# A change to a kernel

A Trainium2 kernel in raw Bass. Each change is traced through the code before it is run; then its result is given, and at the end why.

## The inputs

The reference program's inputs, by name, type and shape:

~~~text
x: float32 [1, 128, 256]
ctx_1024: float32 [1, 12544, 256]
mask_SxS2_ik0: int32 [128, 12544]
mask_BxSxS2_ff0: float32 [1, 128, 12544]
L0_xattn_W: float32 [256, 512]
L0_xattn_b: float32 [256]
L0_attn_ln_g: float32 [256]
L0_attn_ln_b: float32 [256]
L0_attn_W_qkv: float32 [256, 768]
L0_attn_b_qkv: float32 [768]
L0_attn_W_gate: float32 [256, 256]
L0_attn_b_gate: float32 [256]
L0_attn_W_proj: float32 [256, 256]
L0_attn_b_proj: float32 [256]
L0_ffn_Wg: float32 [8, 256]
L0_ffn_W1: float32 [8, 704, 256]
L0_ffn_W2: float32 [8, 704, 256]
L0_ffn_W3: float32 [8, 256, 704]
L1_xattn_w_sim: float32 [768]
L1_xattn_b_sim: float32 [1]
L1_xattn_W_qv: float32 [1024, 256]
L1_xattn_b_qv: float32 [256]
L1_attn_Wk: float32 [256, 256]
L1_attn_Wq: float32 [256, 256]
L1_attn_Wv: float32 [256, 256]
L1_attn_Wu: float32 [256, 256]
L1_attn_kln_w: float32 [16]
L1_attn_kln_b: float32 [16]
L1_attn_qln_w: float32 [16]
L1_attn_qln_b: float32 [16]
L1_ffn_ln_gamma: float32 [256]
L1_ffn_ln_beta: float32 [256]
L1_ffn_fc1_q: int32 [256, 1024]
L1_ffn_fc1_scales: float32 [2, 1024]
L1_ffn_fc1_bias: float32 [1024]
L1_ffn_fc2_q: int32 [1024, 256]
L1_ffn_fc2_scales: float32 [8, 256]
L1_ffn_fc2_bias: float32 [256]
L2_xattn_Wq: float32 [256, 256]
L2_xattn_bq: float32 [256]
L2_xattn_Wk: float32 [256, 256]
L2_xattn_bk: float32 [256]
L2_xattn_Wv: float32 [256, 256]
L2_xattn_bv: float32 [256]
L2_xattn_Wo: float32 [256, 256]
L2_xattn_bo: float32 [256]
L2_attn_Wq: float32 [256, 256]
L2_attn_Wk: float32 [256, 256]
L2_attn_Wv: float32 [256, 256]
L2_attn_Wo: float32 [256, 256]
L2_ffn_gate_w: float32 [8, 256]
L2_ffn_expert_bias: float32 [8]
L2_ffn_w_up: float32 [8, 1024, 256]
L2_ffn_w_down: float32 [8, 256, 1024]
L3_xattn_Wq: float32 [256, 256]
L3_xattn_Wk: float32 [256, 256]
L3_xattn_Wv: float32 [256, 256]
L3_xattn_Wo: float32 [256, 256]
L3_attn_q: float32 [256]
L3_attn_k: float32 [256]
L3_attn_log_decay: float32 [16]
L3_attn_norm_weight: float32 [256]
L3_attn_o_w: float32 [256, 256]
L3_ffn_gate_w: float32 [8, 256]
L3_ffn_wi_gate: float32 [8, 1024, 256]
L3_ffn_wi_up: float32 [8, 1024, 256]
L3_ffn_wo: float32 [8, 256, 1024]
~~~

## The kernel

This version passes the check below. Parts that the changes do not touch are left out, as marked.

~~~python
from contextlib import ExitStack
import numpy as np
import concourse.bass as bass
import concourse.mybir as mybir
F32 = mybir.dt.float32
F32R = mybir.dt.float32r
I32 = mybir.dt.int32
ALU = mybir.AluOpType
ACT = mybir.ActivationFunctionType
X = mybir.AxisListType.X
P = 128
D = 256
KD = D // P
H = 16
DH = D // H
HH = H // KD
NP = H // 2
NK = 12544
TK = 128
HC = 896
CH = 2 * HC
NC = NK // CH
TC = CH // TK
TH = HC // TK
BANK = 512
E = 8
BIG = 3.0e38
MASKED = 1.0e30
CAPACITY = int(P / E * 1.25)
SLOTS = P // 2
assert 2 * CAPACITY <= SLOTS
LAYERS = ["L0x", "L0a", "L0f", "L1x", "L1a", "L1f", "L2x", "L2a", "L2f", "L3x", "L3a", "L3f"]
# ... lines 33 to 38 left out
PACKS = {
    "L0x": dict(w1=512, w2=512, b=256),
# ... lines 41 to 47 left out
    "L2f": dict(gate=16, bias=8),
# ... lines 49 to 54 left out
NORM2 = {"dve": ["var2", "x2", "x2T"], "pool": ["rstd2"], "pe": ["x2T_ps"], "act": []}
TAIL = {"dve": ["o", "oT"], "pool": [], "pe": ["oT_ps", "out"], "act": []}
def stage_lists(layers):
    lists = {e: [] for e in ("pe", "dve", "act", "pool")}
    def add(layer, **stages):
        for e, names in stages.items():
            lists[e] += [f"{layer}.{n}" for n in names]
    for layer in layers:
        add(layer, **(NORM if layer != "L3a" else {"dve": ["var", "xn"], "pool": ["rstd"]}))
        if layer == "L0x":
            add(layer, dve=["mean"], pe=["out"])
        elif layer == "L0a":
            add(layer, **NORM2)
            add(layer, pe=["gate_ps", "qkv_ps", "qkT_ps", *[f"A{b}" for b in range(4)], "num_ps"],
                dve=["g", "qk", "qblk", *[f"AT{b}" for b in range(4)]], act=["sig"])
            add(layer, **TAIL)
        elif layer == "L2a":
            add(layer, pe=["qkv_ps", "qkT_ps", *[f"A{b}" for b in range(4)], "num_ps"],
                dve=["neg", "qk", "qblk", *[f"AT{b}" for b in range(4)]], act=["elu"])
            add(layer, **TAIL)
        elif layer == "L1a":
            add(layer, pe=["qkv_ps", "qkT_ps", *[f"{n}{b}" for n in ("S", "turned") for b in range(4)], "num_ps"],
                dve=["var2", "qk", "kblk", *[f"sm{b}" for b in range(4)]],
                act=["std2", "p0", "p1", "pT0", "p2", "pT1", "p3", "pT2", "pT3"])
            add(layer, **TAIL)
            add(layer, dve=["w"])
        elif layer == "L3a":
# ... lines 82 to 89 stand in the diff
                act=["y0", "y1", "yT1"])
        elif layer in ("L2x", "L3x"):
            add(layer, pe=["q_ps", "qT_ps"], dve=["q", "q4"])
            if layer == "L3x":
                add(layer, dve=["abs", "onep", "ln", "decays"], act=["e", "ln1p", "decay"])
            add(layer, **TAIL)
        elif layer == "L0f":
            add(layer, pe=["logit"], dve=["weights"])
        elif layer == "L2f":
            add(layer, pe=["logit"], dve=["logit", "weights", "var3"], act=["prob"], pool=["rstd3"])
# ... lines 100 to 102 left out
        add(layer, dve=["end"])
    return lists
TB = CH // P
PAIRS = NC * NP
KEY_UNITS = CH // (HC // 2)
# ... lines 108 to 113 left out
KEPT = {"L2x": [0 if c == 1 else 7 if c in WHOLE else 2 for c in range(7)], "L3x": [0] * 7}
# ... lines 115 to 135 left out
        self.at = {u: i for i, u in enumerate(self.units)}
# ... lines 137 to 150 left out
HELD = [(c, b) for c in range(NC) for b in range(KEPT["L2x"][c])]
# ... lines 152 to 154 left out
HELD_AT = 4480
# ... lines 156 to 160 left out
def build(nc, a, layers=LAYERS):
    ctx = ExitStack()
    with ctx:
# ... lines 164 to 167 left out
        S4 = ctx.enter_context(nc.psum_tensor("S4", [P, 4, BANK], F32))
        T2 = ctx.enter_context(nc.psum_tensor("T2", [P, 2, BANK], F32))
        O2 = ctx.enter_context(nc.psum_tensor("O2", [P, 2, BANK], F32))
        S4f = S4[:, :, :].rearrange("p b n -> p (b n)")
# ... lines 172 to 175 left out
        x2T = sb("x2T", [P, KD, P])
# ... lines 177 to 182 left out
        arena = sb("arena", [P, NK])
        ctx_in = sb("ctx_in", [P, 2, KD, HC])
        sc = sb("sc", [P, 3, CH])
        pT_at = nc.sbuf_base
        pT2 = sb("pT", [P, 2 * CH])
        pT = pT2[:, 0:4 * BANK].rearrange("p (b n) -> p b n", b=4)
# ... lines 189 to 194 left out
        work = sb("work", [P, 1536])
# ... lines 196 to 199 left out
        at = KD * CH + 2 * TB * D
# ... lines 201 to 223 left out
        def expert_cols(layer, e, part):
# ... lines 225 to 227 left out
            at = e % n * (size if n == 3 else 3 * KD * 1024)
# ... lines 229 to 243 left out
        at = 0
# ... lines 245 to 249 left out
        def pk(layer, name, k=None):
            at = 0
# ... lines 252 to 255 left out
            piece = packs[LAYERS.index(layer) % 2][:, at:at + w]
            return piece.rearrange("p (k n) -> p k n", k=k) if k else piece
        def half_in(q):
            return ctx_in[:, q] if q < 2 else sc[:, q - 2, :].rearrange("p (k n) -> p k n", k=KD)
# ... lines 260 to 268 left out
        maxes, sums, row, row_max = take(14), take(14), take(1), take(1)
        gmax, bat, rec, prob = take(1), take(1), take(1), take(8)
        rank, both = take(8), take(16)
# ... lines 272 to 274 left out
        oc = work[:, 0:256]
        acc = work[:, 256:512]
# ... lines 277 to 281 left out
        def done(e, ins, name):
            assert STAGES[e][counted[e]] == name, (e, name, STAGES[e][counted[e]])
            counted[e] += 1
            ins.then_inc(stages[e], 1)
        def need(eng, e, name):
            eng.wait_ge(stages[e], STAGES[e].index(name) + 1)
# ... lines 288 to 292 left out
        owned = {"dve": 0, "act": 0}
        def packed(eng, layer):
            eng.wait_ge(pack_in[LAYERS.index(layer) % 2], 16 * (layers.index(layer) // 2 + 1))
        L = {}
        def sems(layer, *names):
            L[layer] = {n: sem(f"{layer}_{n}") for n in names}
        for layer in layers:
            if layer == "L0x":
                sems(layer, "first_in0", "first_in1", "first_in2", "second_in0", "second_in1", "second_in2",
# ... lines 302 to 308 stand in the diff
                     "keys_in10", "keys_in11", "s_ready", "s_taken", "p_ready", "t_ready", "t_dve", "t_act", "pv_done", "o_taken",
                     "delta", "alpha", "acc_taken", "finished", "early_in", "early_ready", "early_taken",
                     "held_in")
            elif layer == "L1f":
                sems(layer, "q_in")
            elif layer == "L3f":
                sems(layer, *[f"{n}_in{b}" for n in ("up", "down") for b in range(4)], "g_ready", "act_done", "h_ready",
                     "t_ready", "t_dve", "t_act", "y_ready", "y_taken")
            elif layer in FF:
                sems(layer, *[f"{n}_in{b}" for n in ("up", "down") for b in range(HELD_BUFFERS[layer])], "g_ready",
                     "act_done", "h_ready", "t_act", "y_ready", "y_taken")
        held_a = arena[:, HELD_AT:HELD_AT + IN_ARENA * 2 * D].rearrange("p (u n) -> p u n", n=2 * D)
        held_b = mask_bias[:, KD * D:KD * D + IN_MASK * 2 * D].rearrange("p (u n) -> p u n", n=2 * D)
        held_c = wide[:, 12288:12288 + IN_WIDE * 2 * D].rearrange("p (u n) -> p u n", n=2 * D)
        def held(of):
            n = HELD.index(of)
# ... lines 325 to 330 left out
        held_out = nc.dram_tensor("held_values", (P, len(HELD) * 2 * D), F32, kind="Internal").ap()
        held_out = held_out.rearrange("p (u n) -> p u n", n=2 * D)
        block = ctx.enter_context(nc.Block())
        @block.sync
        def _(sp):
# ... lines 336 to 342 left out
            def load_early_weights(of, s):
                at = sum(PACKS[of][n] for n in ("wq", "wk"))
                sp.dma_start(mask_bias[:, 0:KD * D], a[f"pack_{of}"][:, at:at + KD * D]).then_inc(s, 16)
# ... lines 346 to 348 left out
            if layers[0] != "L0x":
# ... lines 350 to 373 left out
            def dump_held(n):
# ... lines 375 to 378 left out
                for u in HELD[n * DUMPED:(n + 1) * DUMPED]:
                    sp.dma_start(held_out[:, HELD.index(u)], held(u)).then_inc(s["held_out"], 16)
            def load_early(of):
# ... lines 382 to 384 left out
                if of == "L3x":
                    sp.wait_ge(L["L2x"]["s_taken"], 4 * PAIRS)
                    load_early_weights(of, s["early_in"])
            for i, layer in enumerate(layers):
# ... lines 389 to 404 left out
                elif layer == "L1x":
                    s = L[layer]
                    def load_half(n, q):
                        if q < 2:
                            load_ctx(s[f"ctx_in{q}"], n, q)
                        else:
                            sp.dma_start(half_in(q), a["ctx_cols"][bass.ds(n, 1)].rearrange(
                                "a p k n -> p (a k) n")).then_inc(s[f"ctx_in{q}"], 16)
# ... lines 413 to 418 left out
                    with sp.Fori(1, NC // 2) as n:
                        for q in range(4):
                            sp.wait_ge(s["s_ready"], 4 * n + (q - 3))
                            load_half(4 * n + q, q)
                    for q in range(2):
                        sp.wait_ge(s["s_ready"], 2 * NC - 5 + q)
# ... lines 425 to 428 left out
                    for n in range(2 * NC):
                        if n >= 4:
                            sp.wait_ge(s["pv_ready"], n - 3)
                        load_nat(n)
                    sp.wait_ge(s["s_ready"], 2 * NC)
                    load_early("L2x")
                elif layer in ("L2x", "L3x"):
# ... lines 436 to 446 left out
                    def load_held(c):
                        n, units = HELD.index((c, 0)), plan.kept[c]
                        sp.wait_ge(L["L0x"]["held_out"], 16 * len(HELD))
                        if c >= 2:
                            sp.wait_ge(s["pv_done"], NP * (c - 1))
                        sp.dma_start(vv[:, c % 2, 0:2 * units, :].rearrange("p (u t) d -> p u (t d)", t=2),
                                     held_out[:, n:n + units]).then_inc(s["held_in"], 16)
# ... lines 454 to 457 left out
                    def load_keys(c, hf, half):
                        sp.wait_ge(s["t_dve"], plan.emptied(("K", c, hf, 2 * half + 1)))
                        if c:
                            sp.wait_ge(s["s_ready"], 2 * (NP * (c - 1) + NP // 2 * (hf + 1) - 1) + half + 1)
# ... lines 462 to 465 left out
                    def load_next_ctx(c, half):
                        if c + 1 >= NC:
                            return
                        sp.wait_ge(s["t_ready"], plan.at["K", c, 1, 2 * half + 1] + 1)
# ... lines 470 to 482 left out
                    if layer == "L2x":
                        sp.wait_ge(s["t_ready"], plan.at["K", NC - 1, 1, KEY_UNITS - 1] + 1)
                        load_early("L3x")
                    else:
                        need(sp, "pe", f"{layer}.q_ps")
                        sp.dma_start(packs[1][:, 0:sum(PACKS["L3f"].values())], a["pack_L3f"]).then_inc(pack_in[1], 16)
                        sp.wait_ge(s["s_ready"], 2 * (NP * (NC - 1) + NP // 2))
                        load_expert(0)
                        sp.wait_ge(s["s_ready"], 2 * PAIRS)
# ... lines 492 to 553 left out
        def _(pe):
            mm = nc.tensor.matmul
            def transposes(out, src, n, w=P):
                for t in range(n):
                    last = nc.tensor.transpose(out[0:w, t * P:(t + 1) * P], src[:, t * w:(t + 1) * w], ident)
                return last
            def product(out, lhsT, rhs, n=KD):
                for k in range(n):
                    last = mm(out, lhsT[:, k, :], rhs[:, k, :], start=(k == 0), stop=(k == n - 1))
                return last
            def warm(bank, n):
                for _ in range(n):
                    mm(bank[:, 0:P], ident, ident, start=True, stop=True)
            def early(of, b, bank, free=0):
# ... lines 568 to 572 left out
                for t in (2 * b, 2 * b + 1):
                    half, at = divmod(t, TB // 2)
# ... lines 575 to 578 left out
            def after(n, bank, free=0):
# ... lines 580 to 586 left out
                for t in (2 * b, 2 * b + 1):
                    part, at = divmod(t, TB // 2)
# ... lines 589 to 626 left out
            def tail(layer, wait):
# ... lines 628 to 633 left out
                else:
                    warm(S4[:, 0], wait)
# ... lines 636 to 643 left out
            def qkv(layer, src, wait):
# ... lines 645 to 647 left out
                elif layer == "L0a":
                    pe.wait_ge(L["L0x"]["after_taken"], 3)
# ... lines 650 to 660 left out
                warm(S4[:, 2], wait)
# ... lines 662 to 667 left out
            def cross(layer):
# ... lines 669 to 675 left out
                def key_unit(c, hf, nb):
                    u = ("K", c, hf, nb)
                    pe.wait_ge(s[f"ctx_in{nb // 2}"], 16 * (c + 1))
# ... lines 679 to 683 left out
                    last.then_inc(s["t_ready"], 1)
                def value_unit(c, b):
                    u = ("V", c, b)
                    pe.wait_ge(s[f"ctx_in{(2 * b + 1) // (TB // 2)}"], 16 * (c + 1))
                    bank_free(u)
                    for t in (2 * b, 2 * b + 1):
                        half, at = divmod(t, TB // 2)
# ... lines 691 to 693 left out
                    last.then_inc(s["t_ready"], 1)
                def scores(m, half):
# ... lines 696 to 698 left out
                    if m or half:
                        pe.wait_ge(s["s_taken"], 4 * m + 2 * half)
# ... lines 701 to 705 left out
                    last.then_inc(s["s_ready"], 1)
                def turn(m, g):
                    u = ("T", m, g)
                    if g == 0:
                        pe.wait_ge(s["p_ready"], 2 * m + 1)
                    if 4 * g < TB <= 4 * g + 3:
                        pe.wait_ge(s["p_ready"], 2 * m + 2)
                    bank_free(u)
                    for t in range(4):
                        i, b = divmod(4 * g + t, TB)
                        last = nc.tensor.transpose(ring(plan, u)[:, t * P:(t + 1) * P],
                                                   weights_of(2 * m + i)[:, b * P:(b + 1) * P], ident)
                    last.then_inc(s["t_ready"], 1)
                def multiply(m):
                    c, j = divmod(m, NP)
                    if j == 0:
                        if c == EARLY:
                            pe.wait_ge(s["early_taken"], VALUE_UNITS)
                        else:
                            if plan.kept[c]:
                                pe.wait_ge(s["held_in"], 16 * sum(1 for k in plan.kept[0:c + 1] if k))
                            if plan.kept[c] < VALUE_UNITS:
                                pe.wait_ge(s["t_act"], plan.emptied(("V", c, VALUE_UNITS - 1)))
                    if m % 2 == 0 and m:
                        pe.wait_ge(s["o_taken"], m // 2)
                    pe.wait_ge(s["t_dve"], plan.emptied(("T", m, 4)))
                    pe.wait_ge(s["t_act"], plan.emptied(("T", m, TURNS - 1)))
                    for t in range(2 * TB):
                        i, b = divmod(t, TB)
                        g = t % 4
                        at = (2 * (m % 2) + i) * P
                        last = mm(O2[32 * g:32 * g + 32, 1, at:at + P], vv[:, c % 2, b, j * 32:(j + 1) * 32],
                                  pT2[:, t * P:(t + 1) * P], start=(b < 4), stop=(b >= TB - 4))
                    last.then_inc(s["pv_done"], 1)
                def turn_quad(quad):
# ... lines 741 to 743 left out
                    transposes(ring(plan, u), o_sb, 4).then_inc(s["t_ready"], 1)
# ... lines 745 to 779 left out
            def dispatched(layer):
# ... lines 781 to 791 left out
                def up(p):
                    for j in range(2):
                        for i in range(2):
                            pe.wait_ge(s[f"up_in{(2 * p + i) % 4}"], 16 * (p // 2 + 1))
                        for n in range(2):
                            for k in range(KD):
                                for i in range(2):
                                    w = expert_up((2 * p + i) % 4).rearrange("p (j k n) -> p j k n", j=2, k=KD)
                                    at = (2 * p + i) * SLOTS
# ... lines 801 to 803 left out
                def turn(p):
                    pe.wait_ge(s["h_ready"], p + 1)
                    for j in range(2):
                        transposes(T2[:, j], hid[:, j * BANK:(j + 1) * BANK], 4).then_inc(s["t_ready"], 1)
                def down(p):
                    for i in range(2):
                        pe.wait_ge(s[f"down_in{(2 * p + i) % 4}"], 16 * (p // 2 + 1))
                    pe.wait_ge(s["t_dve"], p + 1)
                    pe.wait_ge(s["t_act"], p + 1)
# ... lines 813 to 836 left out
            def gated_dense(layer):
# ... lines 838 to 861 left out
                if layer == "L0f":
                    pe.wait_ge(L["L0x"]["after_taken"], len(AFTER))
# ... lines 864 to 868 left out
            def dense(layer):
# ... lines 870 to 879 left out
                def down(e):
# ... lines 881 to 883 left out
                    pe.wait_ge(s["t_act"], e + 1)
                    if e >= 2:
                        pe.wait_ge(s["y_taken"], e - 1)
                    product(O2[:, b, 0:D], hidden(b), w, E).then_inc(s["y_ready"], 1)
# ... lines 888 to 893 left out
            for layer in layers:
                norm(layer)
                packed(pe, layer)
                if layer == "L0x":
# ... lines 898 to 904 left out
                    for u, (c, b) in enumerate(PASSING):
                        first = bufs[c % 3].rearrange("p (h k n) -> p h k n", h=2, k=KD)[:, 0]
# ... lines 907 to 929 left out
                if layer in ("L0a", "L2a"):
# ... lines 931 to 933 left out
                    else:
                        after(6, T2[:, 1], 4)
                        after(7, O2[:, 1], 5)
                        pe.wait_ge(L["L0x"]["after_taken"], 6)
# ... lines 938 to 941 left out
                    else:
                        pe.wait_ge(L["L0x"]["after_taken"], 8)
# ... lines 944 to 950 left out
                elif layer == "L1a":
# ... lines 952 to 965 left out
                    for h in range(12, H):
                        last = mm(O2[:, 1, h * DH:(h + 1) * DH], matsT3[:, h, :], vaug[:, h, 0:DH],
# ... lines 968 to 970 left out
                elif layer == "L3a":
                    warm(S4[:, 0], 13)
                    need(pe, "dve", f"{layer}.V")
                    for h in range(H):
                        last = mm(O2[:, 1, h * DH:(h + 1) * DH], decays[:, h, :], vaug[:, h, 0:DH],
# ... lines 976 to 978 left out
                elif layer == "L1f":
                    norm2(layer)
                    need(pe, "dve", f"{layer}.x2T")
# ... lines 982 to 984 left out
                    for i in range(2):
                        done("pe", product(S4[:, i], x2T, w1[:, :, i * BANK:(i + 1) * BANK]), f"{layer}.z_ps{i}")
                    pe.wait_ge(L["L2x"]["early_taken"], VALUE_UNITS)
                    for i in range(2):
                        warm(T2[:, 0], 8 * i)
                        need(pe, "act", f"{layer}.y{i}")
                        done("pe", transposes(S4[:, 2 + i], hid[:, i * BANK:(i + 1) * BANK], 4), f"{layer}.yT_ps{i}")
                    for t in range(8):
                        if t % 4 == 0:
                            need(pe, "act" if t else "dve", f"{layer}.yT{t // 4}")
                        last = mm(O2[:, 0, 0:D], hidT[:, t, :], w2[:, t, :], start=(t == 0), stop=(t == 7))
# ... lines 996 to 998 left out
                elif layer in FF:
                    need(pe, "dve", f"{layer}.xT")
                    if layer == "L2f":
                        pe.wait_ge(L["L3x"]["early_taken"], VALUE_UNITS)
                    done("pe", product(O2[:, 0, 0:E], xT, pk(layer, "gate", KD)), f"{layer}.logit")
                    (dispatched if layer == "L3f" else dense if layer == "L2f" else gated_dense)(layer)
                elif layer == "L1x":
                    s = L[layer]
                    warm(O2[:, 1], 9)
# ... lines 1008 to 1062 stand in the diff
                    fT = arena[:, 1024:1024 + 768].rearrange("p (k n) -> p k n", k=6)
                    for k in range(8):
                        last = mm(O2[:, 1, 0:D], xT[:, k, :] if k < 2 else fT[:, k - 2, :], w[:, k, :],
                                  start=(k == 0), stop=(k == 7))
                    done("pe", last, f"{layer}.out")
        @block.scalar
        def _(act):
            def cross(layer):
                s = L[layer]
                plan = PLANS[layer]
                bias = pk(layer, "bk") if layer == "L2x" else None
                def key_unit(c, hf, nb):
                    u = ("K", c, hf, nb)
                    act.wait_ge(s["t_ready"], plan.at[u] + 1)
# ... lines 1077 to 1080 left out
                    dst = keys_hl[:, 0, nb * (HC // 2):(nb + 1) * (HC // 2)]
                    src = ring(plan, u)[:, 0:HC // 2]
                    if bias is None:
                        ins = nc.scalar.activation(dst, src, ACT.Copy)
                    else:
                        ins = nc.scalar.activation(dst, src, ACT.Identity, bias=bias[:, hf:hf + 1])
                    ins.then_inc(s["up_taken"], 1)
                def value_unit(c, b):
                    u = ("V", c, b)
                    act.wait_ge(s["t_ready"], plan.at[u] + 1)
                    if c >= 2:
                        act.wait_ge(s["pv_done"], NP * (c - 1))
                    nc.scalar.activation(vv[:, c % 2, 2 * b:2 * b + 2, :].rearrange("p t n -> p (t n)"), ring(plan, u),
                                         ACT.Copy).then_inc(s["t_act"], 1)
                def take_turned(m, g):
                    u = ("T", m, g)
                    act.wait_ge(s["t_ready"], plan.at[u] + 1)
                    if m:
                        act.wait_ge(s["pv_done"], m)
                    nc.scalar.activation(pT2[:, g * BANK:(g + 1) * BANK], ring(plan, u), ACT.Copy).then_inc(s["t_act"], 1)
                def take_quad(quad):
                    act.wait_ge(s["pv_done"], 2 * (quad + 1))
                    if quad:
                        act.wait_ge(s["t_ready"], plan.at["O", quad - 1] + 1)
                    nc.scalar.activation(o_sb[:, :], O2[:, 1, :], ACT.Copy).then_inc(s["o_taken"], 1)
                def soften(n):
                    c, h = divmod(n, H)
                    act.wait_ge(s["s_taken"], 4 * (n // 2) + 3 + n % 2)
                    nc.scalar.activation(weights_of(n), weights_of(n), ACT.Exp, bias=n_best[c % 2][:, h:h + 1],
                                         scale=-1.0, accum_out=l_new[c % 2][:, h:h + 1]).then_inc(s["p_ready"], 1)
# ... lines 1111 to 1133 left out
                for m in range(PAIRS):
# ... lines 1135 to 1148 left out
                    if m % NP == NP - 2:
                        act.wait_ge(s["delta"], m // NP + 1)
                        nc.scalar.activation(alpha, alpha, ACT.Exp).then_inc(s["alpha"], 1)
# ... lines 1152 to 1154 left out
            def dispatched(layer):
# ... lines 1156 to 1158 left out
                for p in range(E // 2):
# ... lines 1160 to 1165 left out
                    act.wait_ge(s["t_ready"], 2 * p + 2)
                    nc.scalar.activation(hidT[:, 4:8, :].rearrange("p t n -> p (t n)"), T2[:, 1], ACT.Copy) \
                        .then_inc(s["t_act"], 1)
# ... lines 1169 to 1178 left out
            def dense(layer):
                s = L[layer]
                for e in range(E):
# ... lines 1182 to 1185 left out
                    nc.scalar.activation(arena[:, b * 1024:(b + 1) * 1024].rearrange("p (i n) -> p i n", i=2),
                                         S4[:, 2 * b:2 * b + 2], ACT.Gelu).then_inc(s["t_act"], 1)
            def take_early(of, b, bank):
                s = L[of]
                act.wait_ge(s["early_ready"], b + 1)
                nc.scalar.activation(vv[:, EARLY % 2, 2 * b:2 * b + 2, :].rearrange("p t n -> p (t n)"), bank,
                                     ACT.Copy).then_inc(s["early_taken"], 1)
            def take_after(n, bank):
                act.wait_ge(L["L0x"]["after_ready"], n + 1)
                nc.scalar.activation(held(AFTER[n]), bank, ACT.Copy).then_inc(L["L0x"]["after_taken"], 1)
            for layer in layers:
                if layer == "L0x":
# ... lines 1198 to 1200 left out
                    for c in range(NC):
                        act.wait_ge(s[f"second_in{c % 3}"], 16 * (c // 3 + 1))
                        half = bufs[c % 3].rearrange("p (h k n) -> p h k n", h=2, k=KD)[:, 1]
                        for k in range(KD):
                            nc.scalar.activation(half[:, k], half[:, k], ACT.Copy,
                                                 accum_out=parts4[:, c, 1, k:k + 1]).then_inc(s["second_summed"], 1)
# ... lines 1207 to 1219 left out
                elif layer == "L2a":
# ... lines 1221 to 1223 left out
                    done("act", nc.scalar.activation(work[:, 512:1024], work[:, 512:1024], ACT.Exp), f"{layer}.elu")
# ... lines 1225 to 1228 left out
                elif layer == "L1a":
                    for b, bank in enumerate((T2[:, 1], O2[:, 0], O2[:, 1])):
# ... lines 1231 to 1234 left out
                    def soft(b):
                        need(act, "dve", f"{layer}.sm{b}")
                        piece = mats[:, b * BANK:(b + 1) * BANK]
                        done("act", nc.scalar.activation(piece, piece, ACT.Exp), f"{layer}.p{b}")
                    def take_turned(b):
                        need(act, "pe", f"{layer}.turned{b}")
                        done("act", nc.scalar.activation(matsT[:, b * BANK:(b + 1) * BANK], S4[:, b], ACT.Copy),
                             f"{layer}.pT{b}")
# ... lines 1243 to 1247 left out
                elif layer == "L1f":
                    for b, bank in ((4, T2[:, 1]), (5, O2[:, 1]), (6, S4[:, 3])):
                        take_early("L2x", b, bank)
                    for i in range(2):
                        half_hid = hid[:, i * BANK:(i + 1) * BANK]
# ... lines 1253 to 1255 left out
                    done("act", nc.scalar.activation(hidT[:, 4:8, :].rearrange("p t n -> p (t n)"), S4[:, 3], ACT.Copy),
                         f"{layer}.yT1")
                elif layer in ("L2x", "L3x"):
                    cross(layer)
                elif layer in FF:
                    if layer == "L2f":
                        take_early("L3x", 6, T2[:, 1])
                    if layer != "L0f":
                        need(act, "dve", f"{layer}.logit")
                        done("act", nc.scalar.activation(prob, prob, ACT.Exp, accum_out=row), f"{layer}.prob")
# ... lines 1266 to 1286 stand in the diff
            def link(ins):
                owned["dve"] += 1
                ins.then_inc(own["dve"], 1)
                dve.wait_ge(own["dve"], owned["dve"])
            def bcast(ap, n, inner=True):
                m = ap.shape[1]
                if inner:
                    return ap.unsqueeze(2).to_broadcast([P, m, n])
                return ap.unsqueeze(1).to_broadcast([P, n, m])
            def variance(src, layer, stage):
                link(V.bn_stats(stats, src))
                link(V.bn_aggr(mv, stats))
                done("dve", V.tensor_scalar(mv[:, 1:2], mv[:, 1:2], 1e-5, None, ALU.add), f"{layer}.{stage}")
            def scaled(out, src):
                return V.tensor_scalar(out, src, mv[:, 0:1], rstd, ALU.subtract, ALU.mult)
# ... lines 1302 to 1310 left out
            def norm2(layer):
# ... lines 1312 to 1318 left out
                done("dve", V.tensor_copy(x2T[:, :, :].rearrange("p k n -> p (k n)"), T2[:, 1, 0:D]), f"{layer}.x2T")
            def unpack_weights(b):
                return link(V.scalar_tensor_tensor(fb[:, b, 0:2048], fb[:, b, 0:2048].bitcast(I32), 128.0,
                                                   fb[:, b, 2048:4096], ALU.subtract, ALU.mult))
# ... lines 1323 to 1346 left out
                link(V.tensor_tensor(eye_a, eye_a, C["before"], ALU.mult))
# ... lines 1348 to 1361 left out
            def dispatched(layer):
# ... lines 1363 to 1383 left out
                for p in range(E // 2):
# ... lines 1385 to 1390 left out
                    dve.wait_ge(s["t_ready"], 2 * p + 1)
                    V.tensor_copy(hidT[:, 0:4, :].rearrange("p t n -> p (t n)"), T2[:, 0]).then_inc(s["t_dve"], 1)
                take_slots(E // 2 - 1)
                dve.wait_ge(s["y_ready"], E // 2 + 1)
            def gated_dense(layer):
                s = L[layer]
                def add_up(e):
                    dve.wait_ge(s["y_ready"], e + 1)
                    V.scalar_tensor_tensor(yacc, O2[:, e % 2, 0:D], wts[:, e:e + 1], yacc, ALU.mult, ALU.add) \
                        .then_inc(s["y_taken"], 1)
                    dve.wait_ge(s["y_taken"], e + 1)
# ... lines 1402 to 1420 left out
            def cross(layer):
# ... lines 1422 to 1424 left out
                def key_unit(c, hf, nb):
# ... lines 1426 to 1428 left out
                    src = ring(plan, u)[:, 0:HC // 2]
                    if layer == "L2x":
                        ins = V.scalar_tensor_tensor(low, src, pk(layer, "bk")[:, hf:hf + 1], up.bitcast(F32),
                                                     ALU.add, ALU.subtract)
                    else:
                        ins = V.tensor_tensor(low, src, up.bitcast(F32), ALU.subtract)
                    ins.then_inc(s["t_dve"], 1)
                def take_turned(m, g):
                    u = ("T", m, g)
                    dve.wait_ge(s["t_ready"], plan.at[u] + 1)
                    if m:
                        dve.wait_ge(s["pv_done"], m)
                    V.tensor_copy(pT2[:, g * BANK:(g + 1) * BANK], ring(plan, u)).then_inc(s["t_dve"], 1)
                def take_quad(quad):
                    u = ("O", quad)
                    dve.wait_ge(s["t_ready"], plan.at[u] + 1)
                    h = quad % 4
                    src = ring(plan, u).rearrange("p (a b g m d) -> p a b m d g", a=2, b=2, g=4, m=2)
# ... lines 1447 to 1449 left out
                    last.then_inc(s["t_dve"], 1)
                def take_mask(c):
                    dve.wait_ge(s["mask_in"], 16 * c + 16)
                    if layer == "L2x":
                        ins = V.tensor_scalar(mask_bias[:, :], mask_in.bitcast(I32), 0.0, MASKED, ALU.is_equal, ALU.mult)
                    else:
                        ins = V.tensor_scalar(mask_bias[:, :], mask_in, 1.0e9, None, ALU.mult)
                    ins.then_inc(s["mask_taken"], 1)
                    dve.wait_ge(s["mask_taken"], c + 1)
                def take_scores(n, i):
                    c, h = divmod(n, H)
                    m = n // 2
                    dve.wait_ge(s["s_ready"], 2 * m + i + 1)
                    if i:
                        dve.wait_ge(s["s_taken"], 4 * m + n % 2 + 1)
                    elif m >= 2:
                        dve.wait_ge(s["t_ready"], plan.at["T", m - 2, TURNS - 1] + 1)
                    before, after = (n_half, n_best[c % 2]) if i else (n_best[1 - c % 2], n_half)
                    V.tensor_tensor_reduce(
                        weights_of(n)[:, i * HC:(i + 1) * HC], S4f[:, n % 2 * 2 * BANK:n % 2 * 2 * BANK + HC],
                        mask_bias[:, i * HC:(i + 1) * HC], 1.0, before[:, h:h + 1],
                        ALU.add, ALU.min, after[:, h:h + 1]).then_inc(s["s_taken"], 1)
                def sum_up(c):
                    dve.wait_ge(s["p_ready"], H * (c + 1))
# ... lines 1474 to 1477 left out
                def add_up(c):
                    acc3 = acc.rearrange("p (h d) -> p h d", h=H)
                    V.tensor_tensor(acc3, acc3, bcast(alpha, DH), ALU.mult).then_inc(s["acc_taken"], 1)
                    dve.wait_ge(s["acc_taken"], c + 1)
                    dve.wait_ge(s["t_dve"], plan.emptied(("O", 4 * c + 3)))
                    V.tensor_tensor(acc, acc, oc, ALU.add).then_inc(s["finished"], 1)
                    dve.wait_ge(s["finished"], 3 * c + 3)
# ... lines 1485 to 1529 left out
                for m in range(PAIRS):
# ... lines 1531 to 1544 left out
                    if j == NP - 2:
                        dve.wait_ge(s["s_taken"], 4 * (m + 2))
                        V.tensor_tensor(alpha, n_best[c % 2], n_best[1 - c % 2], ALU.subtract).then_inc(s["delta"], 1)
# ... lines 1548 to 1558 left out
                ins = V.tensor_tensor(x2[:, :].rearrange("p (h d) -> p h d", h=H),
                                      acc.rearrange("p (h d) -> p h d", h=H), bcast(l_sum, DH), ALU.mult)
                if layer == "L2x":
                    link(ins)
                    ins = V.tensor_tensor(x2[:, :], x2[:, :], pk(layer, "bv"), ALU.add)
# ... lines 1564 to 1567 left out
            for layer in layers:
# ... lines 1569 to 1571 left out
                if layer == "L0x":
# ... lines 1573 to 1580 left out
                    for c in range(NC):
                        dve.wait_ge(s[f"first_in{c % 3}"], 16 * (c // 3 + 1))
                        V.tensor_reduce(parts4[:, c, 0], bufs[c % 3].rearrange("p (h k n) -> p h k n", h=2, k=KD)[:, 0],
                                        X, ALU.add).then_inc(s["first_summed"], 1)
# ... lines 1585 to 1712 left out
                elif layer in FF:
# ... lines 1714 to 1720 left out
                    elif layer == "L2f":
                        softmax_gate(layer, pk(layer, "bias"))
# ... lines 1723 to 1725 left out
                        link(V.tensor_reduce(row, wts, X, ALU.add))
                        link(V.tensor_scalar(row, row, 1e-6, None, ALU.add))
                        link(V.reciprocal(row, row))
                        done("dve", V.tensor_scalar(wts, wts, row, None, ALU.mult), f"{layer}.weights")
                    else:
# ... lines 1731 to 1737 left out
                        link(V.tensor_reduce(row, wts, X, ALU.add))
                        link(V.reciprocal(row, row))
                        link(V.tensor_scalar(prob, prob, row, None, ALU.mult))
# ... lines 1741 to 1748 left out
                        need(dve, "pool", f"{layer}.rstd3")
                        link(scaled(yacc, yacc))
                    residual(layer, None, yacc)
                elif layer == "L1x":
                    s = L[layer]
                    w = pk(layer, "w_sim")
                    link(V.tensor_tensor(x2[:, :], xn[:, :], w[:, 0:D], ALU.mult))
                    link(V.tensor_reduce(row, x2[:, :], X, ALU.add))
                    link(V.tensor_tensor(row, row, pk(layer, "b_sim"), ALU.add))
                    link(V.tensor_tensor(x2[:, :], xn[:, :], w[:, 2 * D:3 * D], ALU.mult))
# ... lines 1759 to 1796 stand in the diff
                    need(dve, "pe", f"{layer}.fT_ps")
                    done("dve", V.tensor_copy(arena[:, 1024:1024 + 768], S4f[:, 0:768]), f"{layer}.fT")
                    residual(layer, "out", O2[:, 1, 0:D])
def blocks(w):
    k = w.shape[0] // P
    return w.reshape(k, P, w.shape[1]).transpose(1, 0, 2).reshape(P, k * w.shape[1])
def rows(*vs):
    return [np.broadcast_to(np.reshape(v, (1, -1)), (P, np.size(v))) for v in vs]
def pack(*parts):
    return np.ascontiguousarray(np.concatenate(parts, axis=1))
# ... lines 1807 to 1815 left out
def layout(i):
    c = i["ctx_1024"][0]
    L0W = i["L0_xattn_W"]
    turned = np.arange(D).reshape(KD, NP // 2, 2, DH).transpose(0, 2, 3, 1).ravel()
    out = {
        "x": i["x"][0],
        "consts": constants(),
        "ctx_cols": c.reshape(2 * NC, HC, KD, P).transpose(0, 3, 2, 1),
        "ctx_rows": c.reshape(2 * NC, TH, TK, D).transpose(0, 2, 1, 3).reshape(2 * NC, TK, TH * D),
        "mask_L2x": i["mask_SxS2_ik0"].reshape(P, NC, CH).transpose(1, 0, 2),
        "mask_L3x": i["mask_BxSxS2_ff0"][0].reshape(P, NC, CH).transpose(1, 0, 2),
        "fc1_q": blocks(i["L1_ffn_fc1_q"]),
        "fc2_q": blocks(i["L1_ffn_fc2_q"]),
        "fc1_scales": pack(*rows(i["L1_ffn_fc1_scales"])),
        "fc2_scales": pack(*rows(i["L1_ffn_fc2_scales"])),
        "pack_L0x": pack(blocks(L0W[:, :D].T), blocks(L0W[:, D:].T), *rows(i["L0_xattn_b"])),
        "pack_L0a": pack(blocks(i["L0_attn_W_qkv"]), blocks(i["L0_attn_W_gate"]), blocks(i["L0_attn_W_proj"]),
                         *rows(i["L0_attn_ln_g"], i["L0_attn_ln_b"], i["L0_attn_b_qkv"], i["L0_attn_b_gate"],
                               i["L0_attn_b_proj"])),
        "pack_L0f": pack(blocks(i["L0_ffn_Wg"].T)),
        "pack_L1x": pack(blocks(i["L1_xattn_W_qv"]),
# ... lines 1837 to 1856 left out
    for layer, names in ups.items():
# ... lines 1858 to 1879 left out
~~~

## The check

Each version is built for the chip and then run in the instruction-level simulator with its race detector on. The run must end, and the outputs must be finite and agree with the reference within bounds. A version can fail by a data race, a semaphore race, a deadlock, NaN or inf, wrong values, a read of memory that it has not written, or a refusal by the build. The simulator fills memory that was never written with NaN and refuses most reads of bytes that still belong to an earlier tile. The race detector takes semaphore waits and drains, with what follows from them, as order. Queue order serves between TensorE's matmuls and transposes, except in the row-tile case below; on another engine it does not order a compute instruction's write after an earlier compute instruction's read, whatever the distance. It also counts as data races, when nothing orders them, two engines on one PSUM bank and 32-partition quadrant, reads included; two matmuls from different row tiles of one tiling mode into one bank and quadrant; and two Pool instructions in which different Q7 cores both read or both write the same 16 partitions, the cores being counted from each operand's start partition. A wait on an engine's compute instruction covers its earlier compute instructions. Most reads of SBUF or PSUM bytes last written under another tensor's name are refused, padding included.

## Change 1, to the kernel above

~~~diff
--- before.py
+++ after.py
@@ -82,8 +82,8 @@
             add(layer, pe=["num_ps"], dve=["V", "var2"], pool=["rstd2"])
             add(layer, **TAIL)
         elif layer == "L1x":
-            add(layer, dve=["A", "AT", "max", "gmax", "bat", "f", "fT"], pe=["AT_ps", "hc_ps", "fT_ps", "out"],
-                pool=["gmax"], act=["bat"])
+            add(layer, dve=["A", "AT", "fold", "m", "max", "gmax", "bat", "total", "f", "fT"],
+                pe=["AT_ps", "fold_ps", "m_ps", "hc_ps", "total_ps", "fT_ps", "out"], pool=["gmax"], act=["bat"])
         elif layer == "L1f":
             add(layer, **NORM2)
             add(layer, pe=["z_ps0", "z_ps1", "yT_ps0", "yT_ps1", "out"], dve=["z0", "z1", "yT0"],
@@ -302,7 +302,7 @@
                      "first_summed", "second_summed", "wv_in", "held_ready", "held_taken", "held_out",
                      "after_ready", "after_taken")
             elif layer == "L1x":
-                sems(layer, "ctx_in0", "ctx_in1", "ctx_in2", "ctx_in3", "s_ready", "s_taken", "p_ready", "nat_in0", "nat_in1", "nat_in2", "nat_in3", "t_ready", "t_dve", "t_act",
+                sems(layer, "ctx_in0", "ctx_in1", "ctx_in2", "ctx_in3", "s_ready", "s_taken", "p_ready", "nat_in0", "nat_in1", "nat_in2", "nat_in3", "moved", "lowered", "t_ready", "t_dve", "t_act",
                      "pv_ready")
             elif layer in ("L2x", "L3x"):
                 sems(layer, "ctx_in0", "ctx_in1", "mask_in", "mask_taken", "up_taken", "keys_in00", "keys_in01",
@@ -1008,55 +1008,51 @@
                     need(pe, "dve", f"{layer}.A")
                     done("pe", transposes(T2[:, 1], x2, KD), f"{layer}.AT_ps")
                     need(pe, "dve", f"{layer}.AT")
-                    def sim(n, q, first=False):
-                        pe.wait_ge(s[f"ctx_in{q}"], 16 * n + 16)
-                        if q >= 2 or not first:
-                            pe.wait_ge(s["s_taken"], 4 * n + (q - 1))
-                        for n0, n1 in ((0, BANK), (BANK, HC)):
-                            for k in range(KD):
-                                last = mm(S4f[:, q % 2 * 2 * BANK + n0:q % 2 * 2 * BANK + n1], x2T[:, k, :],
-                                          half_in(q)[:, k, n0:n1], start=(k == 0), stop=(k == KD - 1))
+                    def sim(n):
+                        q = n % 4
+                        pe.wait_ge(s[f"ctx_in{q}"], 16 * (n // 4 + 1))
+                        if n >= 2:
+                            pe.wait_ge(s["moved"], n - 1)
+                        for t in range(TH):
+                            last = product(S4f[:, n % 2 * 2 * BANK + t * P:n % 2 * 2 * BANK + (t + 1) * P],
+                                           half_in(q)[:, :, t * P:(t + 1) * P], x2T)
                         last.then_inc(s["s_ready"], 1)
-                    for q in range(4):
-                        sim(0, q, True)
-                    with pe.Fori(1, NC // 2) as n:
-                        for q in range(4):
-                            sim(n, q)
-                    for q in range(2):
-                        sim(NC // 2, q)
-                    def turn(n):
-                        pe.wait_ge(s["p_ready"], n + 1)
-                        if n:
-                            pe.wait_ge(s["t_dve"], n)
-                            pe.wait_ge(s["t_act"], n)
-                        for g, blocks in ((0, 4), (1, TH - 4)):
-                            transposes(T2[:, g], sc[:, n % 2, 4 * g * TK:(4 * g + blocks) * TK], blocks) \
-                                .then_inc(s["t_ready"], 1)
+                    for n in range(2 * NC):
+                        sim(n)
+                    warm(O2[:, 1], 16)
+                    need(pe, "dve", f"{layer}.fold")
+                    done("pe", transposes(T2[:, 0], work[:, 0:P], 1), f"{layer}.fold_ps")
+                    need(pe, "dve", f"{layer}.m")
+                    done("pe", transposes(T2[:, 1], work[:, 256:256 + P], 1), f"{layer}.m_ps")
                     def multiply(n):
                         pe.wait_ge(s[f"nat_in{n % 4}"], 16 * (n // 4 + 1))
                         for t in range(TH):
-                            if t in (0, 4):
-                                pe.wait_ge(s["t_act" if t else "t_dve"], n + 1)
-                            last = mm(O2[:, 0, 0:D], pT[:, 2 * (n % 2) + t // 4, t % 4 * P:(t % 4 + 1) * P],
+                            if t == 0:
+                                pe.wait_ge(s["p_ready"], n + 2 if n else 1)
+                            elif n == 0 and t == 4:
+                                pe.wait_ge(s["p_ready"], 2)
+                            last = mm(O2[:, 0, 0:D], arena[:, n * HC + t * P:n * HC + (t + 1) * P],
                                       wide[:, (n % 4) * HC * KD + t * D:(n % 4) * HC * KD + (t + 1) * D],
                                       start=(n == 0 and t == 0), stop=(n == 2 * NC - 1 and t == TH - 1))
                         last.then_inc(s["pv_ready"], 1)
-                    warm(T2[:, 1], 20)
-                    turn(0)
-                    for n in range(1, 2 * NC):
-                        turn(n)
-                        multiply(n - 1)
+                    warm(O2[:, 1], 10)
+                    for n in range(2 * NC):
+                        multiply(n)
                         if n == 2:
                             need(pe, "dve", f"{layer}.bat")
-                            done("pe", mm(O2[:, 1, 0:D + 1], sc[:, 2, 0:P], work[:, 512:512 + D + 1], start=True, stop=True),
+                            done("pe", mm(O2[:, 1, 0:D + 1], sc[:, 2, HC:HC + P], work[:, 512:512 + D + 1], start=True, stop=True),
                                  f"{layer}.hc_ps")
-                    multiply(2 * NC - 1)
+                    need(pe, "dve", f"{layer}.total")
+                    for t in range(TH):
+                        last = mm(S4[:, 2, 0:1], sc[:, 2, t * P:(t + 1) * P], work[:, 512 + D:512 + D + 1],
+                                  start=(t == 0), stop=(t == TH - 1))
+                    done("pe", last, f"{layer}.total_ps")
                     warm(T2[:, 0], 3)
                     need(pe, "dve", f"{layer}.f")
                     warm(T2[:, 0], 6)
                     need(pe, "dve", f"{layer}.f")
-                    transposes(S4[:, 0], arena[:, 0:512], 4)
-                    done("pe", transposes(S4[:, 1], arena[:, 512:768], 2), f"{layer}.fT_ps")
+                    transposes(S4[:, 0], sc[:, 0, 0:512], 4)
+                    done("pe", transposes(S4[:, 1], sc[:, 0, 512:768], 2), f"{layer}.fT_ps")
                     warm(T2[:, 0], 3)
                     need(pe, "dve", f"{layer}.fT")
                     w = pk(layer, "w_qv", 8)
@@ -1266,21 +1262,24 @@
                     (dispatched if layer == "L3f" else dense if layer == "L2f" else gated_dense)(layer)
                 elif layer == "L1x":
                     s = L[layer]
-                    need(act, "dve", f"{layer}.max")
                     for n in range(2 * NC):
-                        if n >= 2:
-                            act.wait_ge(s["t_ready"], 2 * (n - 1))
-                        nc.scalar.activation(sc[:, n % 2, 0:HC], arena[:, n * HC:(n + 1) * HC], ACT.Exp, bias=rec,
-                                             accum_out=sums[:, n:n + 1]).then_inc(s["p_ready"], 1)
-                        if n == 0:
+                        if n == HELD_AT // HC:
+                            act.wait_ge(L["L0x"]["held_out"], 16 * len(HELD))
+                        act.wait_ge(s["s_ready"], n + 1)
+                        if n == 2 * NC - 1:
+                            act.wait_ge(s["s_taken"], 2 * NC)
+                        nc.scalar.activation(arena[:, n * HC:(n + 1) * HC], S4f[:, n % 2 * 2 * BANK:n % 2 * 2 * BANK + HC],
+                                             ACT.Copy).then_inc(s["moved"], 1)
+                    for n in range(2 * NC):
+                        at = n * HC
+                        for i, (n0, n1) in enumerate(((0, 4 * P), (4 * P, HC)) if n == 0 else ((0, HC),)):
+                            act.wait_ge(s["lowered"], n + 2 if n else i + 1)
+                            nc.scalar.activation(arena[:, at + n0:at + n1], arena[:, at + n0:at + n1], ACT.Exp) \
+                                .then_inc(s["p_ready"], 1)
+                        if n == 1:
                             need(act, "dve", f"{layer}.gmax")
                             done("act", nc.scalar.activation(bat, row_max, ACT.Exp, bias=gmax, scale=1.0),
                                  f"{layer}.bat")
-                        act.wait_ge(s["t_ready"], 2 * n + 2)
-                        if n >= 2:
-                            act.wait_ge(s["pv_ready"], n - 1)
-                        nc.scalar.activation(pT[:, 2 * (n % 2) + 1, 0:(TH - 4) * P], T2[:, 1, 0:(TH - 4) * P], ACT.Copy) \
-                            .then_inc(s["t_act"], 1)
         @block.vector
         def _(dve):
             V = nc.vector
@@ -1759,38 +1758,68 @@
                     done("dve", V.tensor_tensor(x2[:, :], x2[:, :], w[:, D:2 * D], ALU.add), f"{layer}.A")
                     need(dve, "pe", f"{layer}.AT_ps")
                     done("dve", V.tensor_copy(x2T[:, :, :].rearrange("p k n -> p (k n)"), T2[:, 1, 0:D]), f"{layer}.AT")
-                    dve.wait_ge(L["L0x"]["held_out"], 16 * len(HELD))
-                    with dve.Fori(0, NC) as c:
-                        for i in range(2):
-                            dve.wait_ge(s["s_ready"], 2 * c + (i + 1))
-                            V.tensor_scalar(arena[:, bass.ds(c * CH + i * HC, HC)],
-                                            S4f[:, i * 2 * BANK:i * 2 * BANK + HC], row, None, ALU.add, ALU.max,
-                                            accum_out=maxes[:, bass.ds(2 * c + i, 1)]).then_inc(s["s_taken"], 1)
+                    folded = sc[:, 2, 0:HC]
+                    fold, fold_last = work[:, 0:P], work[:, P:2 * P]
+                    for n in range(2 * NC):
+                        last = n == 2 * NC - 1
+                        dve.wait_ge(s["s_ready" if last else "moved"], n + 1)
+                        src = S4f[:, n % 2 * 2 * BANK:n % 2 * 2 * BANK + HC] if last else arena[:, n * HC:(n + 1) * HC]
+                        if n:
+                            dve.wait_ge(s["s_taken"], n)
+                        if n == 0:
+                            V.tensor_copy(folded, src).then_inc(s["s_taken"], 1)
+                        elif not last:
+                            V.tensor_tensor(folded, src, folded, ALU.max).then_inc(s["s_taken"], 1)
+                            if n == 2 * NC - 2:
+                                dve.wait_ge(s["s_taken"], n + 1)
+                                link(V.tensor_reduce(fold, folded.rearrange("p (t n) -> p n t", n=P), X, ALU.max))
+                        else:
+                            V.tensor_reduce(fold_last, src.rearrange("p (t n) -> p n t", n=P), X, ALU.max) \
+                                .then_inc(s["s_taken"], 1)
                     dve.wait_ge(s["s_taken"], 2 * NC)
-                    link(V.tensor_reduce(row_max, maxes, X, ALU.max))
-                    done("dve", V.tensor_scalar(rec, row_max, -1.0, None, ALU.mult), f"{layer}.max")
+                    done("dve", V.tensor_tensor(fold, fold, fold_last, ALU.max), f"{layer}.fold")
+                    need(dve, "pe", f"{layer}.fold_ps")
+                    link(V.tensor_reduce(row_max, T2[:, 0, 0:P], X, ALU.max))
+                    done("dve", V.tensor_copy(work[:, 256:256 + P], row_max.to_broadcast([P, P])), f"{layer}.m")
+                    need(dve, "dve", f"{layer}.m")
+                    done("dve", V.tensor_tensor(row_max, row_max, row, ALU.add), f"{layer}.max")
+                    def lower(n):
+                        at = n * HC
+                        dve.wait_ge(s["moved"], n + 1)
+                        for n0, n1 in ((0, 4 * P), (4 * P, HC)) if n == 0 else ((0, HC),):
+                            piece = arena[:, at + n0:at + n1].rearrange("p (t n) -> p t n", n=P)
+                            V.tensor_tensor(piece, piece, bcast(T2[:, 1, 0:P], (n1 - n0) // P, False), ALU.subtract) \
+                                .then_inc(s["lowered"], 1)
+                    def add_up(n):
+                        dve.wait_ge(s["p_ready"], n + 2)
+                        other = arena[:, 0:HC] if n == 1 else folded
+                        ins = V.tensor_tensor(folded, other, arena[:, n * HC:(n + 1) * HC], ALU.add)
+                        if n == 2 * NC - 1:
+                            done("dve", ins, f"{layer}.total")
+                        else:
+                            link(ins)
+                    f = [sc[:, 0, k * D:(k + 1) * D] for k in range(3)]
+                    need(dve, "pe", f"{layer}.m_ps")
+                    lower(0)
+                    lower(1)
                     need(dve, "pool", f"{layer}.gmax")
                     done("dve", V.tensor_scalar(gmax, gmax, -1.0, None, ALU.mult), f"{layer}.gmax")
-                    f = [arena[:, k * D:(k + 1) * D] for k in range(3)]
-                    def turned(n):
-                        dve.wait_ge(s["t_ready"], 2 * n + 1)
-                        if n >= 2:
-                            dve.wait_ge(s["pv_ready"], n - 1)
-                        V.tensor_copy(pT[:, 2 * (n % 2), :], T2[:, 0]).then_inc(s["t_dve"], 1)
                     V.tensor_copy(work[:, 512:512 + D], xn[:, :])
                     V.memset(work[:, 512 + D:512 + D + 1], 1.0)
+                    lower(2)
                     need(dve, "act", f"{layer}.bat")
-                    done("dve", V.tensor_copy(sc[:, 2, 0:P], bat.to_broadcast([P, P])), f"{layer}.bat")
-                    for n in range(2 * NC):
-                        turned(n)
-                        if n == 3:
+                    done("dve", V.tensor_copy(sc[:, 2, HC:HC + P], bat.to_broadcast([P, P])), f"{layer}.bat")
+                    for n in range(1, 2 * NC):
+                        if n + 2 < 2 * NC:
+                            lower(n + 2)
+                        add_up(n)
+                        if n == 4:
                             need(dve, "pe", f"{layer}.hc_ps")
                             link(V.reciprocal(wts[:, 0:1], O2[:, 1, D:D + 1]))
                             link(V.tensor_scalar(f[2], O2[:, 1, 0:D], wts[:, 0:1], None, ALU.mult))
                             link(V.tensor_tensor(f[2], f[2], xn[:, :], ALU.mult))
-                    dve.wait_ge(s["p_ready"], 2 * NC)
-                    link(V.tensor_reduce(rec, sums, X, ALU.add))
-                    link(V.reciprocal(rec, rec))
+                    need(dve, "pe", f"{layer}.total_ps")
+                    link(V.reciprocal(rec, S4[:, 2, 0:1]))
                     dve.wait_ge(s["pv_ready"], 2 * NC)
                     link(V.tensor_scalar(f[0], O2[:, 0, 0:D], rec, None, ALU.mult))
                     done("dve", V.tensor_tensor(f[1], xn[:, :], f[0], ALU.mult), f"{layer}.f")
~~~

### Trace

1. Hunks in order.
 - Stage lists: L1x gains `fold`, `m`, `total` on dve and `fold_ps`, `m_ps`, `total_ps` on pe.
 - Semaphores: `moved` and `lowered` are added.
 - PE: `sim(n)` now puts keys on partitions in S4. There are two transposes into T2, `multiply` reads arena, `total_ps` goes to S4 bank 2, and `f` is read from `sc[:,0]`.
 - ACT: copies S4 to arena, then does Exp in place in arena.
 - DVE: folds maxima in `sc[:,2,0:896]`, turns them through T2, lowers arena, adds the weights, and moves `f` to `sc[:,0]` and bat to `sc[:,2,896:1024]`.

2. Stage order. DVE code issues A, AT, fold, m, max, gmax, bat, total, f, fT, and the list is the same. PE issues AT_ps, fold_ps, m_ps, hc_ps, total_ps, fT_ps, out, which matches. ACT has bat alone. The assertion in `done` holds.

3. `sim`. HC=896, TH=7, 14 trips. n=0 writes columns 0..895 (banks 0,1) and n=1 writes 1024..1919 (banks 2,3). Each 128-column group has k=0 start, k=1 stop. Does a later start in the bank spoil an earlier group? The Trainium skill's PSUM page says it clears bits, not data, and each earlier group is already complete, so no. The operands are [128,128] each. n=2 waits `moved` 1 (copy 0) and n=13 waits `moved` 12 (copy 11), so the bank pair is free. `ctx_in{q}` is waited at 16*(n//4+1): n=13 gives q=1, value 64, its fourth load.

4. SP against `sim`. Half 4n+q is loaded after `s_ready` 4n+q-3, meaning the half four earlier has been read. Halves 12 and 13 wait for 9 and 10. One increment per `sim` is kept, so the counts stand. Could the move of `held_out` to ACT's n=5 block SP? `s_ready` can now reach 7 without it. Previously `s_ready` stopped at 2 until it came. The new order waits for it later, so no new cycle arises.

5. Arena writes by ACT. n=5 starts at 4480 = HELD_AT, exactly where the held values begin, and the `held_out` wait precedes it. Blocks 0..4 end at 4480. Earlier users of those blocks: `s_ready` 1 follows all earlier PE work and DVE's AT. The removed DVE wait on `held_out` is regained through `moved` 6. Before that DVE writes only sc, plus semaphores.

6. The last half, n=13, is read by DVE and ACT from banks 2,3. Do they collide? DVE waits `s_ready` 14. ACT has `act.wait_ge(s["s_taken"], 2 * NC)` before its copy, and DVE does not wait for `moved` 14. They are ordered, without a cycle. For the other n, DVE reads arena after `moved` n+1.

7. Fold. n=0 copies, and n=1..12 each wait `s_taken` n before reading and rewriting `folded`. After n=12 there is a wait for 13, and the linked reduce over t gives `fold` [128,128]. n=13 writes `fold_last`, and the wait for 14 precedes the combining max. `folded` is columns 0..895 of `sc[:,2]`. The context halves use sc[:,0] and sc[:,1], so there is no overlap.

8. Turning. T2[:,0] receives [query, key partition], and the reduce gives the raw maximum per query. The broadcast into work[:,256:384] is transposed to T2[:,1], so column q holds max[q] on every partition. `row_max` is rewritten by adding `row`: is the copy's read finished? `need(dve, "dve", f"{layer}.m")` closes it. Softmax cancels `row`, while bat gets the maximum with `row` as before. The Pool lines that make `gmax` are left out; the `max` stage name still exists and marks the same `row_max`.

9. m_ps against AT. T2[:,1] was read by DVE for AT, and PE waited for AT and later for m. No bank conflict.

10. `lower` and Exp. lower(0) increments `lowered` to 1 and 2, lower(1) to 3, lower(13) to 15. ACT waits 1, 2, then n+2, so n=13 waits 15. `lower` waits `moved` n+1, and the DVE fold reads of arena ended at `s_taken` 13. Only one tensor input is in PSUM, which is legal for DVE. The shapes are [P,4,128], [P,3,128] and [P,7,128]. `p_ready` reaches 2 after n=0 and n+2 after n.

11. `multiply`. n=0 tiles 0..3 need `p_ready` 1, and tiles 4..6 need 2. n=7 needs 9 and n=13 needs 15. The lhsT is [keys, queries], wide is [keys, D], and key order t*128+p agrees with `ctx_rows`. There is one start in O2 bank 0; the warm-up and hc_ps are in bank 1.

12. Deadlock around bat. DVE issues lower 0 and 1, gmax, lower(2), then waits for ACT bat. ACT reaches bat after Exp 1, needing `lowered` 3 and gmax, both earlier. PE's hc_ps at n=2 needs `p_ready` 4 from lower(2) and then DVE bat. DVE waits for hc_ps only at n=4, after lower(6). PE `multiply` 0..2 needs nothing later. No cycle.

13. `add_up`. n=1 waits `p_ready` 3 and adds arena blocks 0 and 1 into `folded`, whose last read, the reduce, was linked. n=2..12 are linked, and n=13 ends as `total`. ACT is finished with a block before it is read, and PE only reads it too. `lower(n+2)` touches another block. Values add to the full sum over tiles, and total_ps sums partitions and the seven tiles against the ones column work[:,768], written before bat. S4 bank 2 was last read by ACT's copy 13, which precedes `p_ready` 15 and so `total`.

14. `f` in sc[:,0,0:768]. The last reader of half 10 was sim(10), covered by `s_ready` 14. f[2] is columns 512..767, apart from bat and `folded`. Writing fT over arena[1024:1792] follows PE's fT_ps, after all multiplies, and DVE's linked reads. The warm-ups in T2[:,0] come after DVE's reduce of that bank, since PE has waited for m and total.

15. `load_early("L2x")` follows `s_ready` 14. Its destination lines are partly left out; the printed weights load goes to `mask_bias` and runs only if `of == "L3x"`, and no printed line puts it in sc or arena. The added semaphores number two; no total can be formed.

16. The riskiest access is the shared reading of S4 banks 2,3 at n=13, closed by the `s_taken` 14 wait on ACT. Next is the in-place arena reuse, closed by `moved`, `lowered` and `p_ready`. No fault follows from the printed lines, so the forecast is that the check is passed, with some risk left in the omitted Pool and early-load lines.

Verdict before the run: it passes the check (chance of passing: 82 in 100).

### Result

The version passed the check. It also gave the right result on a Trainium2 chip.

## Why change 1 passed

A near version failed with a data race:

~~~text
PsumBankConflict: PSUM bank conflict (core 0): Activation READ(S4) and the earlier DVE READ(S4) both use PSUM bank 0, partitions 0-31, and nothing orders them: the earlier instruction is DVE instruction #117 and engine Activation is only synchronized with DVE instructions through #116.
Prior Instruction I-15754 : DVE TensorCopy wait:S[L1x_s_ready]>=1 out=[dt.float32@sc_set+3584:[[5376, 128], [1, 896]]] in=[dt.float32@S4_set:[[2048, 128], [1, 896]]]  update:S[L1x_s_taken]++1
[cut]
~~~

From that version to this one:

~~~diff
--- before.py
+++ after.py
@@ -1013,5 +1013,4 @@
                         pe.wait_ge(s[f"ctx_in{q}"], 16 * (n // 4 + 1))
                         if n >= 2:
-                            pe.wait_ge(s["s_taken"], n - 1)
                             pe.wait_ge(s["moved"], n - 1)
                         for t in range(TH):
@@ -1268,4 +1267,6 @@
                             act.wait_ge(L["L0x"]["held_out"], 16 * len(HELD))
                         act.wait_ge(s["s_ready"], n + 1)
+                        if n == 2 * NC - 1:
+                            act.wait_ge(s["s_taken"], 2 * NC)
                         nc.scalar.activation(arena[:, n * HC:(n + 1) * HC], S4f[:, n % 2 * 2 * BANK:n % 2 * 2 * BANK + HC],
                                              ACT.Copy).then_inc(s["moved"], 1)
@@ -1761,14 +1762,17 @@
                     fold, fold_last = work[:, 0:P], work[:, P:2 * P]
                     for n in range(2 * NC):
-                        dve.wait_ge(s["s_ready"], n + 1)
-                        src = S4f[:, n % 2 * 2 * BANK:n % 2 * 2 * BANK + HC]
+                        last = n == 2 * NC - 1
+                        dve.wait_ge(s["s_ready" if last else "moved"], n + 1)
+                        src = S4f[:, n % 2 * 2 * BANK:n % 2 * 2 * BANK + HC] if last else arena[:, n * HC:(n + 1) * HC]
                         if n:
                             dve.wait_ge(s["s_taken"], n)
                         if n == 0:
                             V.tensor_copy(folded, src).then_inc(s["s_taken"], 1)
-                        elif n < 2 * NC - 1:
+                        elif not last:
                             V.tensor_tensor(folded, src, folded, ALU.max).then_inc(s["s_taken"], 1)
+                            if n == 2 * NC - 2:
+                                dve.wait_ge(s["s_taken"], n + 1)
+                                link(V.tensor_reduce(fold, folded.rearrange("p (t n) -> p n t", n=P), X, ALU.max))
                         else:
-                            link(V.tensor_reduce(fold, folded.rearrange("p (t n) -> p n t", n=P), X, ALU.max))
                             V.tensor_reduce(fold_last, src.rearrange("p (t n) -> p n t", n=P), X, ALU.max) \
                                 .then_inc(s["s_taken"], 1)
~~~

The place most likely to break was the shared use of the S4 banks by two readers. Both ACT's copy into arena and DVE's running maximum need every block of scores. In the near version both waited for `s_ready` n+1, neither waited for the other's read, and both read the same banks. The message names that pair: DVE `TensorCopy` #117, with `wait:S[L1x_s_ready]>=1`, reading S4, and an Activation read of S4 bank 0, synchronized with DVE only through #116. The rule comes from the check's text and the message: two engines on one bank and quadrant count, reads included. The Trainium skill's PSUM page says the same of the chip, where colliding readers mostly get wrong data.

Here `dve.wait_ge(s["s_ready" if last else "moved"], n + 1)` with `src` in arena sends DVE to SBUF for n=0..12. Only n=13 is read from S4 by DVE, in banks 2 and 3, and `act.wait_ge(s["s_taken"], 2 * NC)` holds ACT's copy until that reduce is done. PE can then drop its own `s_taken` wait, since `moved` n-1 covers the only S4 reader of the blocks it overwrites, n=0..11.

The trace in hindsight. Step 6 decided it: it names the exact pair and the `s_taken` 14 wait, and notes that DVE reads arena otherwise. Step 4 is right that "Previously `s_ready` stopped at 2 until it came." The old `sim` for q=2 waits `s_taken` 1 and for q=0 and q=1 of the first trip does not wait for `s_taken`, so without `held_out` DVE took nothing and `s_ready` stopped at 2. Steps 8 and 15 rest partly on left-out lines, the Pool `gmax` code and the destinations of `load_early`; the pass settles both for the simulator, and the right result on the chip was seen as well.

To carry over. When a second engine starts reading a PSUM result that another engine already reads, check that a semaphore orders the two reads of each bank and quadrant, since two reads also collide.
